# A change to a kernel

A Trainium2 kernel in raw Bass. Each change is traced through the code before it is run; then its result is given, and at the end why.

## The inputs

From the reference program:

~~~python
kernel_name = 'mk_early_fusion_embed_d1_tok_img1024_r4_0df3c2'
~~~

The reference program's inputs, by name, type and shape:

~~~text
x: float32 [4, 3, 96, 96]
x_txt: int32 [4, 512]
L0_tok_cls_token: float32 [1, 1, 256]
L0_tok_cls_pos_embedding: float32 [1, 1, 256]
L0_tok_ln1_g: float32 [768]
L0_tok_ln1_b: float32 [768]
L0_tok_W: float32 [768, 256]
L0_tok_bias: float32 [256]
L0_tok_ln2_g: float32 [256]
L0_tok_ln2_b: float32 [256]
L0_txt_t0: float32 [5000, 256]
L0_txt_t1: float32 [10000, 64]
L0_txt_t2: float32 [10000, 16]
L0_txt_w0: float32 [256, 256]
L0_txt_w1: float32 [64, 256]
L0_txt_w2: float32 [16, 256]
L0_attn_A_log: float32 [256, 16]
L0_attn_D_param: float32 [256]
L0_attn_W_B: float32 [16, 256]
L0_attn_W_C: float32 [16, 256]
L0_attn_W_delta: float32 [256, 256]
L0_attn_b_delta: float32 [256]
L0_ffn_router_w: float32 [8, 256]
L0_ffn_expert_bias: float32 [8]
L0_ffn_w1: float32 [8, 512, 256]
L0_ffn_w3: float32 [8, 512, 256]
L0_ffn_w2: float32 [8, 256, 512]
L0_ffn_sw1: float32 [2, 512, 256]
L0_ffn_sw3: float32 [2, 512, 256]
L0_ffn_sw2: float32 [2, 256, 512]
~~~

## The kernel

This version passes the check below. Parts that the changes do not touch are left out, as marked.

~~~python
import math
from contextlib import ExitStack
import numpy as np
import concourse.bass as bass
from concourse import mybir
FP32 = mybir.dt.float32
BF16 = mybir.dt.bfloat16
I32 = mybir.dt.int32
U32 = mybir.dt.uint32
ALU = mybir.AluOpType
ACT = mybir.ActivationFunctionType
AX = mybir.AxisListType
P = 128
B = 4
IMG, CH, PATCH = 96, 3, 16
HP = IMG // PATCH
NPATCH = HP * HP
PDIM = CH * PATCH * PATCH
PC = PDIM // P
D = 256
DH = D // P
TXT = 512
KT = TXT // P
NIMG = NPATCH + 1
L = NIMG + TXT
TILES = KT + 1
NT = B * TILES
N = 16
R = P // N
GROUPS = D // R
LC = (L + 1) // 2
LP = 2 * LC
HID = 512
E = 8
NSH = 2
TOPK = 2
KD = D // P
KH = HID // P
CUTS = (0, 5000, 15000, 25000)
DIMS = (256, 64, 16)
ECOLS = sum(DIMS)
NOWHERE = 100000.0
EPS = 1e-5
WC = L // 3
NWC = 3
NG = B * GROUPS
TOKENS = B * L
RT = (TOPK * TOKENS + E * (P - 1)) // P
CT = (TOKENS + P - 1) // P
SLOTS = 8
def tile_rows(k):
    return (NIMG, 0) if k == 0 else (P, NIMG + (k - 1) * P)
def schedule():
    def embed(b):
        out = [("etrans", b, 0)]
        for k in range(KT):
            out += [("etrans", b, k + 1)] * (k + 1 < KT) + [("embed", b, k)]
        return out + [("place", b)]
    def xtrans(b):
        return [("xtrans", b, k) for k in range(TILES)]
    def zproj(b):
        return [("zproj", b, h, c) for h in range(DH) for c in range(2)]
    def bcproj(b):
        return [("bcproj", b, w, c) for w in range(2) for c in range(2)]
    def ytrans(b):
        return [("ytrans", b, k) for k in range(TILES)]
    def second(b):
        return [("x2trans", b, k) for k in range(TILES)] + [("logits", b)]
    def hidden(b):
        return [("hidden", b, j, c) for j in range(NSH * KH) for c in range(NWC)]
    def down(b):
        return [("down", b, k) for k in range(TILES)]
    soft = [("abs",), ("exp",), ("log",), ("delta",), ("part1", 0), ("part2", 0), ("dx",), ("part1", 1), ("part2", 1)]
    before = ([("gather", 0)] + [(x, m) for m in range(2) for x in ("image", "imtrans", "immul", "image2")]
              + embed(0) + [("stats1", 0), ("norm1", 0)] + xtrans(0) + zproj(0) + [(x[0], 0) + x[1:] for x in soft[:4]]
              + bcproj(0) + [(x[0], 0) + x[1:] for x in soft[4:]] + [("gather", 1)])
    beside = [[] for _ in range(NG + 8)]
    def spread(items, first, last):
        for n, x in enumerate(items):
            beside[first + n * (last - first) // len(items)].append(x)
    for b in range(B):
        o = b * GROUPS
        if b > 1:
            spread(down(b - 2), o, o + 10)
        if b:
            spread(ytrans(b - 1), o + 4, o + 7)
        if b + 1 < B:
            n = b + 1
            spread(embed(n), o, o + 4)
            beside[o + 5].append(("stats1", n))
            beside[o + 6].append(("norm1", n))
            spread(xtrans(n), o + 7, o + 9)
            spread(zproj(n), o + 9, o + 11)
            spread(bcproj(n), o + 12, o + 15)
            for x, at in zip(soft, (12, 13, 14, 16, 16, 18, 19, 20, 22)):
                beside[o + at].append((x[0], n) + x[1:])
        if b + 2 < B:
            beside[o + 10].append(("gather", b + 2))
        if b:
            beside[o + 7].append(("stats2", b - 1))
            beside[o + 8].append(("norm2", b - 1))
            spread(second(b - 1), o + 10, o + 13)
            spread(hidden(b - 1), o + 13, o + 31)
    spread(down(B - 2), NG, NG + 3)
    after = (ytrans(B - 1) + [("stats2", B - 1), ("norm2", B - 1)] + second(B - 1) + [("route",)]
             + hidden(B - 1) + down(B - 1))
    return before, beside, after
USES_BANK = ("imtrans", "immul", "etrans", "embed", "place", "xtrans", "zproj", "bcproj", "ytrans",
             "x2trans", "logits", "hidden", "down")
def embed_scan_moe(nc, a):
    before, beside, after = schedule()
    order = {}
    for x in before + [y for p in beside for y in p] + after:
        if x[0] in USES_BANK:
            order[x] = len(order)
    norms = {}
    for x in before + [y for p in beside for y in p] + after:
        if x[0] in ("image", "immul", "stats1", "stats2"):
            norms[x] = len(norms) + 1
    def bank_of(x):
        return order[x] % 2
    def turn_of(x):
        return order[x] // 2 + 1
    ctx = ExitStack()
    with ctx:
        def sem(name):
            return ctx.enter_context(nc.semaphore(name))
        def sb(name, shape, dt=FP32, where=ctx):
            return where.enter_context(nc.sbuf_tensor(name, shape, dt))
        h_all = sb("h_all", [P, NT, D])
        x2_all = sb("x2_all", [P, NT, D])
        ident = sb("ident", [P, P])
        ones = sb("ones", [P, P])
        before_me = sb("before_me", [P, P])
        router = sb("router", [P, KD, E])
        ebias = sb("ebias", [1, E])
        logit = sb("logit", [P, NT, E])
        valid = sb("valid", [P, NT])
        desc = sb("desc", [P, NT, E])
        tile_marks = sb("tile_marks", [P, E, CT])
        tile_ids = sb("tile_ids", [1, RT, E])
        keep = sb("keep", [P, E, NT])
# ... lines 143 to 163 left out
        shared_mem = ExitStack()
        w1s = sb("w1s", [P, KD, NSH, HID], where=shared_mem)
        w3s = sb("w3s", [P, KD, NSH, HID], where=shared_mem)
        w2s = sb("w2s", [P, KH, NSH, D], where=shared_mem)
        gated = sb("gated", [P, NSH * KH, L], where=shared_mem)
        x2T = sb("x2T", [P, KD, L], where=shared_mem)
        tanh_h = sb("tanh_h", [P, 2, WC], where=shared_mem)
        silu_h = sb("silu_h", [P, 2, WC], where=shared_mem)
        flat = gated[:, :, :].rearrange("p a b -> p (a b)")
        pair = 2 * NPATCH
        patches = flat[0:pair, 0:2 * PDIM].rearrange("p (m c) -> p m c", m=2)
        w_tok = flat[:, 2 * PDIM:2 * PDIM + PC * D].rearrange("p (c d) -> p c d", c=PC)
        pT = flat[:, 2 * PDIM + PC * D:2 * PDIM + PC * D + 2 * PC * pair].rearrange("p (m c t) -> p m c t", m=2, c=PC)
        scan_mem = ExitStack()
        parts = sb("parts", [P, 2, 3, DH, LP], BF16, scan_mem)
        stack = sb("stack", [96, 2, 2 * 4, LP], BF16, scan_mem)
# ... lines 180 to 185 left out
        ring = sb("ring", [P, SLOTS, LP], where=scan_mem)
        rows = sb("rows", [P, KT * ECOLS], where=scan_mem)
        erow = rows[:, :].rearrange("p (k c) -> p k c", k=KT)
        xn = rows[:, 0:TILES * D].rearrange("p (k c) -> p k c", k=TILES)
        eT = sb("eT", [P, 2, 3, P], where=scan_mem)
        yT = sb("yT", [P, DH, LP], where=scan_mem)
        w_emb = sb("w_emb", [P, 3, D], where=scan_mem)
        w_delta = sb("w_delta", [P, KD, D], where=scan_mem)
        w_bc = sb("w_bc", [P, KD, 2, P], where=scan_mem)
        b_delta = sb("b_delta", [P, DH], where=scan_mem)
        d_par = sb("d_par", [P, DH], where=scan_mem)
        a_neg = sb("a_neg", [P, GROUPS], where=scan_mem)
        sel_f = ring[0:96, 0, 0:4 * P].rearrange("p (i m) -> p i m", i=4)
        sel = sb("sel", [96, 4, P], BF16, scan_mem)
# ... lines 200 to 206 left out
        b1 = sb("b1", [P, PC], where=scan_mem)
        tok_bias = sb("tok_bias", [1, D], where=scan_mem)
        g2, b2, pos = (x2_all[0:pair, NT - 1 - i, :] for i in range(3))
        shift = sb("shift", [pair, 2, NIMG], where=scan_mem)
        cls = sb("cls", [2, D], where=scan_mem)
        cls_put = sb("cls_put", [2, NIMG], where=scan_mem)
        himg = sb("himg", [pair, 2, D], where=scan_mem)
        istat = sb("istat", [pair, 2, 6], where=scan_mem)
        imv = sb("imv", [pair, 2], where=scan_mem)
        scan_mem.close()
        shared_mem.close()
        route_mem = ExitStack()
        ctx.enter_context(route_mem)
        xg = sb("xg", [P, 2, D], where=route_mem)
        xgT = sb("xgT", [P, 2, KD, P], where=route_mem)
        rsilu = sb("rsilu", [P, 2, HID], where=route_mem)
        rgate = sb("rgate", [P, 2, HID], where=route_mem)
        rgT = sb("rgT", [P, 2, KH, P], where=route_mem)
        ry = sb("ry", [P, 2, D], where=route_mem)
        back = sb("back", [P, 4, TOPK, D], where=route_mem)
        used = (2 * D + 2 * KD * P + 6 * HID + 2 * D + 4 * TOPK * D)
        shared_size = KD * NSH * HID * 2 + KH * NSH * D + NSH * KH * L + KD * L + 4 * WC
        sb("filler", [P, shared_size - used + 64], where=route_mem)
        w1r = sb("w1r", [P, KD, E, HID], where=route_mem)
        w3r = sb("w3r", [P, KD, E, HID], where=route_mem)
        w2r = sb("w2r", [P, KH, E, D], where=route_mem)
        sorted_x = nc.dram_tensor("sorted_x", (RT * P, D), FP32).ap()
        sorted_y = nc.dram_tensor("sorted_y", (RT * P, D), FP32).ap()
        psum = ctx.enter_context(nc.psum_tensor("psum", [P, 8, 512], FP32))
        p_delta = psum[:, 0:2, 0:LC]
        p_dx = psum[:, 2:4, 0:LC]
# ... lines 238 to 243 left out
        routed_in = sem("routed_in")
# ... lines 245 to 248 left out
        bank_free = [sem("bank_free0"), sem("bank_free1")]
# ... lines 250 to 265 left out
        spread_delta = sem("spread_delta")
        spread_dx = sem("spread_dx")
        decay_ready = sem("decay_ready")
        bx_ready = sem("bx_ready")
        state_ready = sem("state_ready")
        abs_ready = sem("abs_ready")
        exp_ready = sem("exp_ready")
        silu_ready = sem("silu_ready")
        hc_ready = sem("hc_ready")
        summed = sem("summed")
        y_ready = sem("y_ready")
        x2_ready = sem("x2_ready")
        tanh_ready = sem("tanh_ready")
        var_ready = sem("var_ready")
        rstd_ready = sem("rstd_ready")
        dve_done = sem("dve_done")
        act_done = sem("act_done")
        both_ready = sem("both_ready")
        rank_ready = sem("rank_ready")
# ... lines 285 to 302 left out
        block = ctx.enter_context(nc.Block())
        def taken(eng, x):
            eng.wait_ge(bank_free[bank_of(x)], turn_of(x))
        def all_taken(eng, *last):
            for x in last:
                taken(eng, x)
        def read_by_pe(eng, *last):
            for x in last:
                eng.wait_ge(bank_full[bank_of(x)], turn_of(x))
        def places(visit_scan, visit):
            for x in before:
                visit(x)
            for G, items in enumerate(beside):
                visit_scan(G)
                for x in items:
                    visit(x)
            for x in after:
                visit(x)
        def group(G):
            b, g = divmod(G, GROUPS)
            h, g = divmod(g, GROUPS // DH)
            i, j = divmod(g, 4)
            return b, h, i, j
        IMAGE_LOADS, CONST_LOADS = 5, 20
        RESTACKS = 3 * 4
        @block.sync
        def _(sp):
            sp.dma_start(ids[:, :], a["ids"]).then_inc(ids_in, 16)
            sp.dma_start(patches, a["patches"].rearrange("(m p) c -> p m c", m=2)).then_inc(image_in, 16)
            sp.dma_start(ident[:, :], a["ident"]).then_inc(image_in, 16)
            sp.dma_start(g1[:, :], a["ln1_g"]).then_inc(image_in, 16)
            sp.dma_start(b1[:, :], a["ln1_b"]).then_inc(image_in, 16)
            sp.dma_start(w_tok, a["W"].rearrange("(c p) d -> p c d", p=P)).then_inc(image_in, 16)
            for dst, src in ((w_emb[:, :, :], a["w_emb"]),
                             (tok_bias[:, :], a["tok_bias"]),
# ... lines 338 to 346 left out
                             (desc[:, :, :], a["desc"])):
                sp.dma_start(dst, src).then_inc(const_in, 16)
            for dst, src in ((w1s, a["sw1"]), (w3s, a["sw3"]), (w2s, a["sw2"]),
                             (tile_marks, a["tile_marks"]), (tile_ids, a["tile_ids"]), (keep, a["keep"])):
                sp.dma_start(dst[tuple([slice(None)] * len(dst.shape))], src).then_inc(shared_in, 16)
            sp.wait_ge(zeroed, 1)
            sp.dma_start(sorted_x.rearrange("(j p) d -> p j d", p=P),
                         x2_all[:, 0, :].unsqueeze(1).to_broadcast([P, RT, D])).then_inc(zero_out, 16)
            for b in range(B):
                for h in range(DH):
                    sp.wait_ge(part3, 2 * (b + 1))
                    if b:
                        sp.wait_ge(spread_dx, (b - 1) * GROUPS + (h + 1) * GROUPS // DH)
                    for q in range(3):
                        for j in range(4):
                            sp.dma_start(stack[32 * q:32 * q + 32, :, 4 * h + j, :],
                                         parts[32 * j:32 * j + 32, :, q, h, :]).then_inc(stack_in[h], 16)
            sp.wait_ge(x2_ready, B)
            all_taken(sp, ("ytrans", B - 1, TILES - 2), ("ytrans", B - 1, TILES - 1))
            sp.wait_ge(summed, NG // 4)
            for w, src in ((w1r, a["w1"]), (w3r, a["w3"]), (w2r, a["w2"])):
                for e in range(E):
                    sp.dma_start(w[:, :, e, :], src[:, :, e, :]).then_inc(routed_in, 16)
            all_taken(sp, ("down", B - 1, TILES - 2), ("down", B - 1, TILES - 1))
            sp.wait_ge(scattered, 16 * TOPK * NT)
            for j in range(RT):
                if j >= 2:
                    sp.wait_ge(xgt_full, j - 1)
                sp.dma_start(xg[:, j % 2, :], sorted_x[j * P:(j + 1) * P, :]).then_inc(xg_in[j % 2], 16)
            for t in range(NT):
                b, k = divmod(t, TILES)
                n, c0 = tile_rows(k)
                sp.wait_ge(result_ready, t + 1)
                sp.dma_start(a["out"][b, c0:c0 + n, :], h_all[0:n, t, :]).then_inc(out_done[t % 4], 16)
            for i in range(4):
                sp.wait_ge(out_done[i], 16 * (NT // 4))
        @block.gpsimd
        def _(pool):
            nc.gpsimd.memset(minus_half[:, :], -0.5)
            nc.gpsimd.memset(rows[:, :], 0.0).then_inc(rows_zero, 1)
            pool.wait_ge(rows_zero, 1)
            def scan_part(G):
                pass
            def item(x):
                if x in norms:
                    rows_, cols_ = (pair, 1) if x[0] in ("image", "immul") else (P, TILES)
# ... lines 393 to 395 left out
                elif x[0] == "gather":
# ... lines 397 to 403 left out
                    for k in range(KT):
                        c0 = 0
                        for t in range(3):
                            pool.indirect_dma_start(
                                erow[:, k, c0:c0 + DIMS[t]], None, a[f"t{t}"],
                                bass.IndirectOffsetOnAxis(ap=local[:, t, b * KT + k:b * KT + k + 1], axis=0),
                                bounds_check=CUTS[t + 1] - CUTS[t] - 1, oob_is_err=False).then_inc(rows_in[b], 16)
                            c0 += DIMS[t]
                elif x[0] == "part1":
# ... lines 413 to 423 left out
            for t in range(NT):
                n, _ = tile_rows(t % TILES)
                for k in range(TOPK):
                    pool.indirect_dma_start(
                        sorted_x, bass.IndirectOffsetOnAxis(ap=slot[k][0:n, t:t + 1], axis=0),
                        x2_all[0:n, t, :], None).then_inc(scattered, 16)
            pool.wait_ge(y_out[0], 16 * ((RT + 1) // 2))
            pool.wait_ge(y_out[1], 16 * (RT // 2))
# ... lines 432 to 440 left out
        def _(pe):
            def enter(x):
                n = order[x]
                if n >= 2:
                    pe.wait_ge(bank_free[n % 2], n // 2)
                return fill[n % 2]
            def leave(x, ins):
                ins.then_inc(bank_full[bank_of(x)], 1)
            def scan_part(G):
                if G < NG:
                    b, h, i, j = group(G)
                    if G % (GROUPS // DH) == 0:
                        pe.wait_ge(stack_in[h], 16 * RESTACKS * (b + 1))
                    if G == 0:
                        pe.wait_ge(sel_ready, 1)
                    if G:
                        pe.wait_ge(decay_ready, G)
                    for c in range(2):
                        last = nc.tensor.matmul(p_delta[:, c, :], sel[:, i, :], stack[:, 0, 4 * h + j, c * LC:(c + 1) * LC],
                                                start=True, stop=True)
                    last.then_inc(spread_delta, 1)
                    if G:
                        pe.wait_ge(bx_ready, G)
                    for c in range(2):
                        last = nc.tensor.matmul(p_dx[:, c, :], sel[:, i, :], stack[:, 1, 4 * h + j, c * LC:(c + 1) * LC],
                                                start=True, stop=True)
                    last.then_inc(spread_dx, 1)
                if 6 <= G < NG + 4 and G % 4 == 2:
                    q = G // 4 - 1
                    b, h, i, _ = group(4 * q)
                    pe.wait_ge(hc_ready, 4 * q + 4)
                    if i == 0 and q:
                        pe.wait_ge(y_ready, q // 4)
# ... lines 474 to 479 left out
            def item(x):
# ... lines 481 to 542 left out
                elif kind == "ytrans":
                    b, k = x[1:]
                    n, c0 = tile_rows(k)
                    f = enter(x)
                    pe.wait_ge(y_ready, DH * (b + 1))
                    for h in range(DH):
                        last = nc.tensor.transpose(f[0:n, h * P:(h + 1) * P], yT[:, h, c0:c0 + n], ident[:, :])
# ... lines 550 to 553 left out
                    f = enter(x)
                    pe.wait_ge(x2_ready, b + 1)
                    for h in range(DH):
                        last = nc.tensor.transpose(f[:, h * P:h * P + n], x2_all[0:n, b * TILES + k, h * P:(h + 1) * P],
                                                   ident[0:n, 0:n])
                    leave(x, last)
                elif kind == "logits":
                    b = x[1]
                    f = enter(x)
                    all_taken(pe, ("x2trans", b, TILES - 2), ("x2trans", b, TILES - 1))
                    for k in range(TILES):
                        n, c0 = tile_rows(k)
                        for h in range(KD):
                            nc.tensor.matmul(f[0:n, k * E:(k + 1) * E], x2T[:, h, c0:c0 + n], router[:, h, :],
                                             start=(h == 0), stop=False)
                        last = nc.tensor.matmul(f[0:n, k * E:(k + 1) * E], ones[0:1, 0:n], ebias[:, :], start=False, stop=True)
                    leave(x, last)
                elif kind == "hidden":
                    b, j, c = x[1:]
                    e, m = divmod(j, KH)
                    f = enter(x)
                    if b == 0 and j == 0 and c == 0:
# ... lines 576 to 579 left out
                                                    x2T[:, k, c * WC:(c + 1) * WC], start=(k == 0), stop=(k == KD - 1))
                    leave(x, last)
                elif kind == "down":
                    b, k = x[1:]
                    n, c0 = tile_rows(k)
                    f = enter(x)
                    all_taken(pe, ("hidden", b, NSH * KH - 1, NWC - 2), ("hidden", b, NSH * KH - 1, NWC - 1))
                    for j in range(NSH * KH):
                        e, m = divmod(j, KH)
                        last = nc.tensor.matmul(f[0:n, 0:D], gated[:, j, c0:c0 + n], w2s[:, m, e, :],
                                                start=(j == 0), stop=(j == NSH * KH - 1))
                    leave(x, last)
                elif kind == "route":
                    pe.wait_ge(both_ready, 1)
                    m = both[:, :, :].rearrange("p t e -> p (t e)")
                    nc.tensor.matmul(psum[:, 0, 0:NT * E], before_me[:, :], m, start=True, stop=True)
                    nc.tensor.matmul(psum[:, 1, 0:NT * E], ones[:, :], m, start=True, stop=True).then_inc(rank_ready, 1)
            pe.wait_ge(image_in, 16 * IMAGE_LOADS)
            places(scan_part, item)
            def xtrans(j):
                pe.wait_ge(xg_in[j % 2], 16 * (j // 2 + 1))
                if j:
                    pe.wait_ge(xgT_ready, j)
                for h in range(KD):
                    last = nc.tensor.transpose(psum[:, 0, h * P:(h + 1) * P], xg[:, j % 2, h * P:(h + 1) * P], ident[:, :])
                last.then_inc(xgt_full, 1)
            def up(j):
                pe.wait_ge(xgT_ready, j + 1)
                if j >= 2:
                    pe.wait_ge(rgate_ready, j - 1)
                ex = pe.value_load(tile_expert[0:1, j:j + 1], min_val=0, max_val=E - 1)
                for w, bank in ((w1r, 1 + j % 2), (w3r, 3 + j % 2)):
                    for k in range(KD):
                        last = nc.tensor.matmul(psum[:, bank, :], xgT[:, j % 2, k, :],
                                                w[:, k, bass.ds(ex, 1), :], start=(k == 0), stop=(k == KD - 1))
                    last.then_inc(up_done, 1)
            def gtrans(j):
                pe.wait_ge(rgate_ready, j + 1)
                if j >= 2:
                    pe.wait_ge(rgT_ready, j - 1)
                for m in range(KH):
                    last = nc.tensor.transpose(psum[:, 5 + j % 2, m * P:(m + 1) * P], rgate[:, j % 2, m * P:(m + 1) * P],
                                               ident[:, :])
                last.then_inc(rgt_full, 1)
            def down(j):
                pe.wait_ge(rgT_ready, j + 1)
                if j:
                    pe.wait_ge(ry_ready, j)
                ex = pe.value_load(tile_expert[0:1, j:j + 1], min_val=0, max_val=E - 1)
                for m in range(KH):
                    last = nc.tensor.matmul(psum[:, 7, 0:D], rgT[:, j % 2, m, :], w2r[:, m, bass.ds(ex, 1), :],
                                            start=(m == 0), stop=(m == KH - 1))
                last.then_inc(down_done, 1)
# ... lines 633 to 644 left out
        def _(act):
            steps = [0]
            def link(ins):
                steps[0] += 1
                ins.then_inc(act_done, 1)
                act.wait_ge(act_done, steps[0])
            def full(x):
                act.wait_ge(bank_full[bank_of(x)], turn_of(x))
                return fill[bank_of(x)]
# ... lines 654 to 657 left out
            def scan_part(G):
                if G < NG:
                    b, h, i, j = group(G)
                    act.wait_ge(spread_delta, G + 1)
                    if G >= 2:
                        act.wait_ge(state_ready, G - 1)
                    nc.scalar.activation(decay[:, G % 2, :].rearrange("p (c t) -> p c t", c=2), p_delta, ACT.Exp,
                                         scale=a_neg[:, G % GROUPS:G % GROUPS + 1]).then_inc(decay_ready, 1)
            def item(x):
# ... lines 667 to 690 left out
                elif kind == "zproj":
# ... lines 692 to 695 left out
                    nc.scalar.activation(zed[:, h, c * LC:(c + 1) * LC], f[:, 0:LC], ACT.Identity,
                                         bias=b_delta[:, h:h + 1]).then_inc(bank_free[bank_of(x)], 1)
                elif kind == "abs":
                    b = x[1]
                    all_taken(act, ("zproj", b, 1, 0), ("zproj", b, 1, 1))
                    nc.scalar.activation(aux[:, :, :], zed[:, :, :], ACT.Abs).then_inc(abs_ready, 1)
                elif kind == "exp":
                    act.wait_ge(abs_ready, x[1] + 1)
                    nc.scalar.activation(aux[:, :, :], aux[:, :, :], ACT.Exp, scale=-1.0).then_inc(exp_ready, 1)
                elif kind == "log":
                    act.wait_ge(exp_ready, x[1] + 1)
                    nc.scalar.activation(aux[:, :, :], aux[:, :, :], ACT.Ln, bias=1.0).then_inc(log_ready, 1)
                elif kind == "bcproj":
                    b, w, c = x[1:]
                    f = full(x)
                    if b >= 2:
                        act.wait_ge(hc_ready, (b - 1) * GROUPS)
                    nc.scalar.copy((Bn, Cn)[w][:, b % 2, c * LC:(c + 1) * LC], f[:, 0:LC]).then_inc(bank_free[bank_of(x)], 1)
                elif kind == "part1":
                    b, v = x[1:]
                    act.wait_ge((delta_ready, dx_ready)[v], b + 1)
                    if b and v == 0:
                        for h in range(DH):
                            act.wait_ge(stack_in[h], 16 * RESTACKS * b)
                    nc.scalar.copy(parts[:, v, 0, :, :], zed[:, :, :]).then_inc(part1, 1)
                elif kind == "part2":
                    b, v = x[1:]
                    act.wait_ge(rest1, 2 * b + v + 1)
                    nc.scalar.copy(parts[:, v, 1, :, :], aux[:, :, :]).then_inc(part2, 1)
                elif kind == "x2trans":
                    b, k = x[1:]
                    n, c0 = tile_rows(k)
                    f = full(x)
                    if b and k == 0:
                        read_by_pe(act, ("hidden", b - 1, NSH * KH - 1, NWC - 2), ("hidden", b - 1, NSH * KH - 1, NWC - 1))
                    nc.scalar.copy(x2T[:, :, c0:c0 + n],
                                   f[:, 0:2 * P].rearrange("p (h t) -> p h t", h=2)[:, :, 0:n]).then_inc(bank_free[bank_of(x)], 1)
                elif kind == "logits":
                    b = x[1]
                    f = full(x)
                    act.wait_ge(zeroed, 1)
                    nc.scalar.copy(logit[0:NIMG, b * TILES, :], f[0:NIMG, 0:E])
                    nc.scalar.copy(logit[:, b * TILES + 1:(b + 1) * TILES, :],
                                   f[:, E:TILES * E].rearrange("p (k e) -> p k e", e=E)).then_inc(bank_free[bank_of(x)], 1)
                elif kind == "hidden":
                    b, j, c = x[1:]
                    f = full(x)
                    n = (b * NSH * KH + j) * NWC + c
                    if n >= 2:
                        act.wait_ge(silu_ready, n - 1)
                    nc.scalar.activation(tanh_h[:, n % 2, :], f[:, 0:WC], ACT.Tanh, scale=0.5).then_inc(tanh_ready, 1)
                elif kind == "route":
                    act.wait_ge(gap_ready, 1)
                    nc.scalar.activation(gate[1][:, :], gate[1][:, :], ACT.Exp).then_inc(gap_exp, 1)
            places(scan_part, item)
            for j in range(RT + 1):
                if j < RT:
                    act.wait_ge(xgt_full, j + 1)
                    if j >= 2:
                        act.wait_ge(up_done, 2 * (j - 1))
                    nc.scalar.copy(xgT[:, j % 2, :, :].rearrange("p c t -> p (c t)"), psum[:, 0, 0:D]).then_inc(xgT_ready, 1)
                if j >= 1:
                    if j >= 2:
                        y = j - 2
                        act.wait_ge(down_done, y + 1)
                        if y >= 2:
                            act.wait_ge(y_out[y % 2], 16 * (y // 2))
                        nc.scalar.copy(ry[:, y % 2, :], psum[:, 7, 0:D]).then_inc(ry_ready, 1)
                        act.wait_ge(ry_ready, y + 1)
                        act.dma_start(sorted_y[y * P:(y + 1) * P, :], ry[:, y % 2, :]).then_inc(y_out[y % 2], 16)
# ... lines 766 to 772 left out
            act.wait_ge(y_out[y % 2], 16 * (y // 2))
            nc.scalar.copy(ry[:, y % 2, :], psum[:, 7, 0:D]).then_inc(ry_ready, 1)
            act.wait_ge(ry_ready, y + 1)
            act.dma_start(sorted_y[y * P:(y + 1) * P, :], ry[:, y % 2, :]).then_inc(y_out[y % 2], 16)
        @block.vector
        def _(dve):
            steps = [0]
            def link(ins):
                steps[0] += 1
                ins.then_inc(dve_done, 1)
                dve.wait_ge(dve_done, steps[0])
            def full(x):
                dve.wait_ge(bank_full[bank_of(x)], turn_of(x))
                return fill[bank_of(x)]
            v = nc.vector
# ... lines 788 to 803 left out
            def scan_part(G):
                if G < NG:
                    b, h, i, j = group(G)
                    if G % GROUPS == 0:
                        all_taken(dve, ("bcproj", b, 1, 0), ("bcproj", b, 1, 1))
                    dve.wait_ge(spread_dx, G + 1)
                    if G >= SLOTS:
                        dve.wait_ge(summed, (G - SLOTS) // 4 + 1)
                    v.tensor_tensor(ring[:, G % SLOTS, :].rearrange("p (c t) -> p c t", c=2), p_dx,
                                    Bn[:, b % 2, :].rearrange("p (c t) -> p c t", c=2), ALU.mult).then_inc(bx_ready, 1)
                if 1 <= G <= NG:
                    s = G - 1
                    dve.wait_ge(decay_ready, s + 1)
                    dve.wait_ge(bx_ready, s + 1)
                    r = ring[:, s % SLOTS, :]
                    v.tensor_tensor_scan(r, decay[:, s % 2, :], r, 0.0, ALU.mult, ALU.add).then_inc(state_ready, 1)
                if 2 <= G <= NG + 1:
                    s = G - 2
                    dve.wait_ge(state_ready, s + 1)
                    r = ring[:, s % SLOTS, :]
                    v.tensor_tensor(r, r, Cn[:, (s // GROUPS) % 2, :], ALU.mult).then_inc(hc_ready, 1)
                if G >= 19 and (G - 19) % 16 == 0:
                    n = (G - 19) // 16
                    b, h = divmod(n, DH)
                    dve.wait_ge(summed, 4 * (n + 1))
                    if b:
                        read_by_pe(dve, ("ytrans", b - 1, TILES - 2), ("ytrans", b - 1, TILES - 1))
                    v.scalar_tensor_tensor(yT[:, h, :].rearrange("p (c t) -> p c t", c=2),
                                           xT[:, b % 2, h, :].rearrange("p (c t) -> p c t", c=2), d_par[:, h:h + 1], p_y,
                                           ALU.mult, ALU.add).then_inc(y_ready, 1)
            def stats(src):
                for k in range(TILES):
                    last = v.bn_stats(stat[:, k, :], src[:, k, :])
                link(last)
                for k in range(TILES):
                    last = v.bn_aggr(mv[:, k, :], stat[:, k, :])
                link(last)
                v.tensor_scalar(var_eps[:, :], mv[:, :, 1], EPS, None, ALU.add).then_inc(var_ready, 1)
            def norm(dst, src, turn):
                dve.wait_ge(rstd_ready, turn)
                for k in range(TILES):
                    last = v.tensor_scalar(dst[:, k, :], src[:, k, :], mv[:, k, 0:1], rstd[:, k:k + 1],
                                           ALU.subtract, ALU.mult)
                return last
            def item(x):
                kind = x[0]
                if kind == "image":
# ... lines 851 to 856 left out
                    link(v.bn_aggr(imv[:, :], istat[:, :, :].rearrange("p a b -> p (a b)")))
                    v.tensor_scalar(var_eps[0:pair, 0:1], imv[:, 1:2], EPS, None, ALU.add).then_inc(var_ready, 1)
                    dve.wait_ge(rstd_ready, norms[x])
                    v.tensor_scalar(patches[:, m, :], patches[:, m, :], imv[:, 0:1], rstd[0:pair, 0:1],
                                    ALU.subtract, ALU.mult).then_inc(patch_ready, 1)
                elif kind == "imtrans":
                    m = x[1]
                    f = full(x)
                    src = f[:, 0:PC * pair].rearrange("p (c t) -> p c t", c=PC)
                    v.tensor_tensor(pT[:, m, :, :], src, g1[:, :].unsqueeze(2).to_broadcast([P, PC, pair]),
                                    ALU.mult).then_inc(bank_free[bank_of(x)], 1)
                    taken(dve, x)
                    v.tensor_tensor(pT[:, m, :, :], pT[:, m, :, :], b1[:, :].unsqueeze(2).to_broadcast([P, PC, pair]),
# ... lines 870 to 879 left out
                elif kind == "image2":
# ... lines 881 to 884 left out
                    link(v.tensor_tensor(himg[:, m, :], himg[:, m, :], b2, ALU.add))
                    v.tensor_tensor(himg[:, m, :], himg[:, m, :], pos, ALU.add).then_inc(himg_ready, 1)
                elif kind == "stats1":
                    b = x[1]
# ... lines 889 to 897 left out
                elif kind == "dx":
                    b = x[1]
                    dve.wait_ge(rest1, 2 * b + 1)
                    dve.wait_ge(part3, 2 * b + 1)
                    v.tensor_tensor(zed[:, :, :], zed[:, :, :], xT[:, b % 2, :, :], ALU.mult).then_inc(dx_ready, 1)
                elif kind == "ytrans":
                    b, k = x[1:]
                    n, _ = tile_rows(k)
                    f = full(x)
                    t = b * TILES + k
                    v.tensor_tensor(h_all[0:n, t, :], h_all[0:n, t, :], f[0:n, 0:D], ALU.add).then_inc(bank_free[bank_of(x)], 1)
                elif kind == "stats2":
                    b = x[1]
# ... lines 911 to 914 left out
                    if b == 0:
                        dve.wait_ge(zero_out, 16)
                    norm(x2_all[:, b * TILES:(b + 1) * TILES, :],
                         h_all[:, b * TILES:(b + 1) * TILES, :], norms[("stats2", b)]).then_inc(x2_ready, 1)
                elif kind == "hidden":
                    b, j, c = x[1:]
                    f = full(x)
                    n = (b * NSH * KH + j) * NWC + c
                    dve.wait_ge(tanh_ready, n + 1)
                    if b and j == 0 and c == 0:
                        read_by_pe(dve, ("down", b - 1, TILES - 2), ("down", b - 1, TILES - 1))
                    v.scalar_tensor_tensor(silu_h[:, n % 2, :], tanh_h[:, n % 2, :], 1.0, f[:, 0:WC],
                                           ALU.add, ALU.mult).then_inc(silu_ready, 1)
                    dve.wait_ge(silu_ready, n + 1)
                    v.scalar_tensor_tensor(gated[:, j, c * WC:(c + 1) * WC], f[:, WC:2 * WC], 0.5, silu_h[:, n % 2, :],
                                           ALU.mult, ALU.mult).then_inc(bank_free[bank_of(x)], 1)
                elif kind == "down":
                    b, k = x[1:]
                    n, _ = tile_rows(k)
                    f = full(x)
                    t = b * TILES + k
                    v.tensor_tensor(h_all[0:n, t, :], h_all[0:n, t, :], f[0:n, 0:D], ALU.add).then_inc(bank_free[bank_of(x)], 1)
                elif kind == "route":
                    route()
            def route():
# ... lines 940 to 955 left out
                v.tensor_tensor(both[:, :, :], both[:, :, :], valid[:, :].unsqueeze(2).to_broadcast([P, NT, E]),
                                ALU.mult).then_inc(both_ready, 1)
                dve.wait_ge(gap_exp, 1)
                link(v.tensor_scalar(gate[0][:, :], gate[1][:, :], 1.0, None, ALU.add))
# ... lines 960 to 1003 left out
def position_table():
    f = np.float32
    y, x = np.meshgrid(np.arange(HP), np.arange(HP), indexing="ij")
    omega = np.arange(D // 4, dtype=f) / f(D // 4 - 1)
    omega = f(1.0) / np.power(f(10000.0), omega)
    y = y.reshape(-1)[:, None].astype(f) * omega[None, :]
    x = x.reshape(-1)[:, None].astype(f) * omega[None, :]
    return np.concatenate((np.sin(x), np.cos(x), np.sin(y), np.cos(y)), axis=1).astype(f)
# ... lines 1012 to 1024 left out
    sel = np.zeros((96, 4, P), f)
# ... lines 1026 to 1043 left out
def layout(x, x_txt, **w):
# ... lines 1045 to 1061 left out
    a["w_delta"] = t["W_delta"].T.reshape(KD, P, D).transpose(1, 0, 2)
    bc = np.stack([t["W_B"], t["W_C"]]).transpose(2, 0, 1).reshape(KD, P, 2, N)
    a["w_bc"] = np.repeat(bc.transpose(1, 0, 2, 3), R, axis=3)
    a["b_delta"] = t["b_delta"].reshape(DH, P).T
    a["d_par"] = t["D_param"].reshape(DH, P).T
    a["router"] = t["router_w"].T.reshape(KD, P, E).transpose(1, 0, 2)
    a["ebias"] = t["expert_bias"].reshape(1, E)
    for n in ("w1", "w3", "sw1", "sw3"):
        v = t[n]
        a[n] = v.transpose(2, 0, 1).reshape(KD, P, v.shape[0], HID).transpose(1, 0, 2, 3)
    for n in ("w2", "sw2"):
        v = t[n]
        a[n] = v.transpose(2, 0, 1).reshape(KH, P, v.shape[0], D).transpose(1, 0, 2, 3)
    return a
def kernel(**inputs):
# ... lines 1077 to 1088 left out
    for name, v in arrays.items():
        feed[f"in_{name}"] = v
        a[name] = nc.dram_tensor(f"in_{name}", v.shape, _mybir.dt.from_np(v.dtype), kind="ExternalInput").ap()
    a["out"] = nc.dram_tensor("out", (B, L, D), FP32, kind="ExternalOutput").ap()
# ... lines 1093 to 1096 left out
~~~

## The check

Each version is built for the chip and then run in the instruction-level simulator with its race detector on. The run must end, and the outputs must be finite and agree with the reference within bounds. A version can fail by a data race, a semaphore race, a deadlock, NaN or inf, wrong values, a read of memory that it has not written, or a refusal by the build. The simulator fills memory that was never written with NaN and refuses most reads of bytes that still belong to an earlier tile.

## Change 1, to the kernel above

~~~diff
--- before.py
+++ after.py
@@ -43,6 +43,7 @@
 EPS = 1e-5
 WC = L // 3
 NWC = 3
+UPS = 2
 NG = B * GROUPS
 TOKENS = B * L
 RT = (TOPK * TOKENS + E * (P - 1)) // P
@@ -65,7 +66,7 @@
     def ytrans(b):
         return [("ytrans", b, k) for k in range(TILES)]
     def second(b):
-        return [("x2trans", b, k) for k in range(TILES)] + [("logits", b)]
+        return [("x2trans", b, k) for k in range(TILES)] + [("scores", b, 0), ("scores", b, 1), ("logits", b)]
     def hidden(b):
         return [("hidden", b, j, c) for j in range(NSH * KH) for c in range(NWC)]
     def down(b):
@@ -106,7 +107,7 @@
              + hidden(B - 1) + down(B - 1))
     return before, beside, after
 USES_BANK = ("imtrans", "immul", "etrans", "embed", "place", "xtrans", "zproj", "bcproj", "ytrans",
-             "x2trans", "logits", "hidden", "down")
+             "x2trans", "scores", "logits", "hidden", "down")
 def embed_scan_moe(nc, a):
     before, beside, after = schedule()
     order = {}
@@ -133,7 +134,7 @@
         ones = sb("ones", [P, P])
         before_me = sb("before_me", [P, P])
         router = sb("router", [P, KD, E])
-        ebias = sb("ebias", [1, E])
+        ebias = sb("ebias", [E, 1])
         logit = sb("logit", [P, NT, E])
         valid = sb("valid", [P, NT])
         desc = sb("desc", [P, NT, E])
@@ -167,7 +168,8 @@
         w2s = sb("w2s", [P, KH, NSH, D], where=shared_mem)
         gated = sb("gated", [P, NSH * KH, L], where=shared_mem)
         x2T = sb("x2T", [P, KD, L], where=shared_mem)
-        tanh_h = sb("tanh_h", [P, 2, WC], where=shared_mem)
+        up_h = sb("up_h", [P, UPS, 2, WC], where=shared_mem)
+        tanh_h = sb("tanh_h", [P, UPS, WC], where=shared_mem)
         silu_h = sb("silu_h", [P, 2, WC], where=shared_mem)
         flat = gated[:, :, :].rearrange("p a b -> p (a b)")
         pair = 2 * NPATCH
@@ -189,6 +191,7 @@
         xn = rows[:, 0:TILES * D].rearrange("p (k c) -> p k c", k=TILES)
         eT = sb("eT", [P, 2, 3, P], where=scan_mem)
         yT = sb("yT", [P, DH, LP], where=scan_mem)
+        scoreT = yT[0:E, 0, :]
         w_emb = sb("w_emb", [P, 3, D], where=scan_mem)
         w_delta = sb("w_delta", [P, KD, D], where=scan_mem)
         w_bc = sb("w_bc", [P, KD, 2, P], where=scan_mem)
@@ -210,7 +213,7 @@
         shift = sb("shift", [pair, 2, NIMG], where=scan_mem)
         cls = sb("cls", [2, D], where=scan_mem)
         cls_put = sb("cls_put", [2, NIMG], where=scan_mem)
-        himg = sb("himg", [pair, 2, D], where=scan_mem)
+        himg = x2_all[0:pair, NT - 5:NT - 3, :]
         istat = sb("istat", [pair, 2, 6], where=scan_mem)
         imv = sb("imv", [pair, 2], where=scan_mem)
         scan_mem.close()
@@ -225,7 +228,7 @@
         ry = sb("ry", [P, 2, D], where=route_mem)
         back = sb("back", [P, 4, TOPK, D], where=route_mem)
         used = (2 * D + 2 * KD * P + 6 * HID + 2 * D + 4 * TOPK * D)
-        shared_size = KD * NSH * HID * 2 + KH * NSH * D + NSH * KH * L + KD * L + 4 * WC
+        shared_size = KD * NSH * HID * 2 + KH * NSH * D + NSH * KH * L + KD * L + (2 + 3 * UPS) * WC
         sb("filler", [P, shared_size - used + 64], where=route_mem)
         w1r = sb("w1r", [P, KD, E, HID], where=route_mem)
         w3r = sb("w3r", [P, KD, E, HID], where=route_mem)
@@ -275,7 +278,7 @@
         summed = sem("summed")
         y_ready = sem("y_ready")
         x2_ready = sem("x2_ready")
-        tanh_ready = sem("tanh_ready")
+        gated_ready = sem("gated_ready")
         var_ready = sem("var_ready")
         rstd_ready = sem("rstd_ready")
         dve_done = sem("dve_done")
@@ -309,13 +312,15 @@
         def read_by_pe(eng, *last):
             for x in last:
                 eng.wait_ge(bank_full[bank_of(x)], turn_of(x))
-        def places(visit_scan, visit):
+        def places(visit_scan, visit, visit_end=None):
             for x in before:
                 visit(x)
             for G, items in enumerate(beside):
                 visit_scan(G)
                 for x in items:
                     visit(x)
+                if visit_end:
+                    visit_end(G)
             for x in after:
                 visit(x)
         def group(G):
@@ -356,7 +361,7 @@
                 for h in range(DH):
                     sp.wait_ge(part3, 2 * (b + 1))
                     if b:
-                        sp.wait_ge(spread_dx, (b - 1) * GROUPS + (h + 1) * GROUPS // DH)
+                        sp.wait_ge(spread_delta, (b - 1) * GROUPS + (h + 1) * GROUPS // DH)
                     for q in range(3):
                         for j in range(4):
                             sp.dma_start(stack[32 * q:32 * q + 32, :, 4 * h + j, :],
@@ -365,6 +370,8 @@
             all_taken(sp, ("ytrans", B - 1, TILES - 2), ("ytrans", B - 1, TILES - 1))
             sp.wait_ge(summed, NG // 4)
             for w, src in ((w1r, a["w1"]), (w3r, a["w3"]), (w2r, a["w2"])):
+                if w is w2r:
+                    taken(sp, ("logits", B - 1))
                 for e in range(E):
                     sp.dma_start(w[:, :, e, :], src[:, :, e, :]).then_inc(routed_in, 16)
             all_taken(sp, ("down", B - 1, TILES - 2), ("down", B - 1, TILES - 1))
@@ -454,17 +461,18 @@
                     if G == 0:
                         pe.wait_ge(sel_ready, 1)
                     if G:
+                        pe.wait_ge(bx_ready, G)
+                    for c in range(2):
+                        last = nc.tensor.matmul(p_dx[:, c, :], sel[:, i, :], stack[:, 1, 4 * h + j, c * LC:(c + 1) * LC],
+                                                start=True, stop=True)
+                    last.then_inc(spread_dx, 1)
+                    if G:
                         pe.wait_ge(decay_ready, G)
                     for c in range(2):
                         last = nc.tensor.matmul(p_delta[:, c, :], sel[:, i, :], stack[:, 0, 4 * h + j, c * LC:(c + 1) * LC],
                                                 start=True, stop=True)
                     last.then_inc(spread_delta, 1)
-                    if G:
-                        pe.wait_ge(bx_ready, G)
-                    for c in range(2):
-                        last = nc.tensor.matmul(p_dx[:, c, :], sel[:, i, :], stack[:, 1, 4 * h + j, c * LC:(c + 1) * LC],
-                                                start=True, stop=True)
-                    last.then_inc(spread_dx, 1)
+            def scan_sums(G):
                 if 6 <= G < NG + 4 and G % 4 == 2:
                     q = G // 4 - 1
                     b, h, i, _ = group(4 * q)
@@ -557,16 +565,22 @@
                         last = nc.tensor.transpose(f[:, h * P:h * P + n], x2_all[0:n, b * TILES + k, h * P:(h + 1) * P],
                                                    ident[0:n, 0:n])
                     leave(x, last)
+                elif kind == "scores":
+                    b, c = x[1:]
+                    w = (LC, L - LC)[c]
+                    f = enter(x)
+                    all_taken(pe, ("x2trans", b, TILES - 2), ("x2trans", b, TILES - 1))
+                    for h in range(KD):
+                        last = nc.tensor.matmul(f[0:E, 0:w], router[:, h, :], x2T[:, h, c * LC:c * LC + w],
+                                                start=(h == 0), stop=(h == KD - 1))
+                    leave(x, last)
                 elif kind == "logits":
                     b = x[1]
                     f = enter(x)
-                    all_taken(pe, ("x2trans", b, TILES - 2), ("x2trans", b, TILES - 1))
+                    all_taken(pe, ("scores", b, 0), ("scores", b, 1))
                     for k in range(TILES):
                         n, c0 = tile_rows(k)
-                        for h in range(KD):
-                            nc.tensor.matmul(f[0:n, k * E:(k + 1) * E], x2T[:, h, c0:c0 + n], router[:, h, :],
-                                             start=(h == 0), stop=False)
-                        last = nc.tensor.matmul(f[0:n, k * E:(k + 1) * E], ones[0:1, 0:n], ebias[:, :], start=False, stop=True)
+                        last = nc.tensor.transpose(f[0:n, k * E:(k + 1) * E], scoreT[:, c0:c0 + n], ident[0:E, 0:E])
                     leave(x, last)
                 elif kind == "hidden":
                     b, j, c = x[1:]
@@ -583,7 +597,7 @@
                     b, k = x[1:]
                     n, c0 = tile_rows(k)
                     f = enter(x)
-                    all_taken(pe, ("hidden", b, NSH * KH - 1, NWC - 2), ("hidden", b, NSH * KH - 1, NWC - 1))
+                    pe.wait_ge(gated_ready, NSH * KH * NWC * (b + 1))
                     for j in range(NSH * KH):
                         e, m = divmod(j, KH)
                         last = nc.tensor.matmul(f[0:n, 0:D], gated[:, j, c0:c0 + n], w2s[:, m, e, :],
@@ -595,7 +609,7 @@
                     nc.tensor.matmul(psum[:, 0, 0:NT * E], before_me[:, :], m, start=True, stop=True)
                     nc.tensor.matmul(psum[:, 1, 0:NT * E], ones[:, :], m, start=True, stop=True).then_inc(rank_ready, 1)
             pe.wait_ge(image_in, 16 * IMAGE_LOADS)
-            places(scan_part, item)
+            places(scan_part, item, scan_sums)
             def xtrans(j):
                 pe.wait_ge(xg_in[j % 2], 16 * (j // 2 + 1))
                 if j:
@@ -730,6 +744,14 @@
                         read_by_pe(act, ("hidden", b - 1, NSH * KH - 1, NWC - 2), ("hidden", b - 1, NSH * KH - 1, NWC - 1))
                     nc.scalar.copy(x2T[:, :, c0:c0 + n],
                                    f[:, 0:2 * P].rearrange("p (h t) -> p h t", h=2)[:, :, 0:n]).then_inc(bank_free[bank_of(x)], 1)
+                elif kind == "scores":
+                    b, c = x[1:]
+                    w = (LC, L - LC)[c]
+                    f = full(x)
+                    if c == 0:
+                        all_taken(act, ("ytrans", b, TILES - 2), ("ytrans", b, TILES - 1))
+                    nc.scalar.activation(scoreT[:, c * LC:c * LC + w], f[0:E, 0:w], ACT.Identity,
+                                         bias=ebias[:, :]).then_inc(bank_free[bank_of(x)], 1)
                 elif kind == "logits":
                     b = x[1]
                     f = full(x)
@@ -741,9 +763,10 @@
                     b, j, c = x[1:]
                     f = full(x)
                     n = (b * NSH * KH + j) * NWC + c
-                    if n >= 2:
-                        act.wait_ge(silu_ready, n - 1)
-                    nc.scalar.activation(tanh_h[:, n % 2, :], f[:, 0:WC], ACT.Tanh, scale=0.5).then_inc(tanh_ready, 1)
+                    if n >= UPS:
+                        act.wait_ge(gated_ready, n - UPS + 1)
+                    nc.scalar.activation(tanh_h[:, n % UPS, :], f[:, 0:WC], ACT.Tanh, scale=0.5)
+                    nc.scalar.copy(up_h[:, n % UPS, :, :].rearrange("p a c -> p (a c)"), f[:, 0:2 * WC]).then_inc(bank_free[bank_of(x)], 1)
                 elif kind == "route":
                     act.wait_ge(gap_ready, 1)
                     nc.scalar.activation(gate[1][:, :], gate[1][:, :], ACT.Exp).then_inc(gap_exp, 1)
@@ -827,7 +850,7 @@
                     b, h = divmod(n, DH)
                     dve.wait_ge(summed, 4 * (n + 1))
                     if b:
-                        read_by_pe(dve, ("ytrans", b - 1, TILES - 2), ("ytrans", b - 1, TILES - 1))
+                        read_by_pe(dve, ("ytrans", b - 1, TILES - 2), ("ytrans", b - 1, TILES - 1), ("logits", b - 1))
                     v.scalar_tensor_tensor(yT[:, h, :].rearrange("p (c t) -> p c t", c=2),
                                            xT[:, b % 2, h, :].rearrange("p (c t) -> p c t", c=2), d_par[:, h:h + 1], p_y,
                                            ALU.mult, ALU.add).then_inc(y_ready, 1)
@@ -918,16 +941,15 @@
                          h_all[:, b * TILES:(b + 1) * TILES, :], norms[("stats2", b)]).then_inc(x2_ready, 1)
                 elif kind == "hidden":
                     b, j, c = x[1:]
-                    f = full(x)
+                    taken(dve, x)
                     n = (b * NSH * KH + j) * NWC + c
-                    dve.wait_ge(tanh_ready, n + 1)
                     if b and j == 0 and c == 0:
                         read_by_pe(dve, ("down", b - 1, TILES - 2), ("down", b - 1, TILES - 1))
-                    v.scalar_tensor_tensor(silu_h[:, n % 2, :], tanh_h[:, n % 2, :], 1.0, f[:, 0:WC],
+                    v.scalar_tensor_tensor(silu_h[:, n % 2, :], tanh_h[:, n % UPS, :], 1.0, up_h[:, n % UPS, 0, :],
                                            ALU.add, ALU.mult).then_inc(silu_ready, 1)
                     dve.wait_ge(silu_ready, n + 1)
-                    v.scalar_tensor_tensor(gated[:, j, c * WC:(c + 1) * WC], f[:, WC:2 * WC], 0.5, silu_h[:, n % 2, :],
-                                           ALU.mult, ALU.mult).then_inc(bank_free[bank_of(x)], 1)
+                    v.scalar_tensor_tensor(gated[:, j, c * WC:(c + 1) * WC], up_h[:, n % UPS, 1, :], 0.5, silu_h[:, n % 2, :],
+                                           ALU.mult, ALU.mult).then_inc(gated_ready, 1)
                 elif kind == "down":
                     b, k = x[1:]
                     n, _ = tile_rows(k)
@@ -1065,7 +1087,7 @@
     a["b_delta"] = t["b_delta"].reshape(DH, P).T
     a["d_par"] = t["D_param"].reshape(DH, P).T
     a["router"] = t["router_w"].T.reshape(KD, P, E).transpose(1, 0, 2)
-    a["ebias"] = t["expert_bias"].reshape(1, E)
+    a["ebias"] = t["expert_bias"].reshape(E, 1)
     for n in ("w1", "w3", "sw1", "sw3"):
         v = t[n]
         a[n] = v.transpose(2, 0, 1).reshape(KD, P, v.shape[0], HID).transpose(1, 0, 2, 3)
~~~

### Trace

1. Hunks in order.
   - `UPS = 2`. `second` gains `("scores", b, 0/1)`, and `USES_BANK` gains "scores".
   - `ebias` becomes [8,1]. `up_h` [P,2,2,183] is new and `tanh_h` is sized by UPS.
   - `scoreT = yT[0:8,0,:]`. `himg` moves to `x2_all` slots 15:17. `shared_size` follows. `gated_ready` replaces `tanh_ready`.
   - `places` gets an end hook. sp's stack wait changes from `spread_dx` to `spread_delta`, and the w2r load waits on `logits(3)`.
   - PE: dx before delta, sums after the items, new `scores`, `logits` by transpose, `down` waits on `gated_ready`.
   - ACT: new `scores`; `hidden` copies both halves out and frees the bank. DVE: the yT write also waits on logits; `hidden` reads SBUF. The host reshapes `ebias`.

2. Sizes: NIMG=37, L=549, TILES=5, NT=20, LC=275, LP=550, WC=183, GROUPS=32, NG=128, pair=72. Scores widths are 275 and 274, so the columns are 0:275 and 275:549, all of x2T. The output f[0:8,0:275] is 1100 bytes, inside one 2 KiB bank.

3. Do bank numbers stay consistent? `order` is built from the same lists, so each scores item takes an order number. It is filled once by `leave` and freed once by ACT's activation. A bank's next fill waits `bank_free[n % 2], n // 2`, so free number t always precedes fill t+1. Increments from ACT (hidden) and DVE (down) on one semaphore are therefore chained through PE, and a `taken` wait is monotone. No ambiguous count arises.

4. Scores operands. `router[:, h, :]` [128,8] is stationary and `x2T` [128,w] moving, giving [8,w], with start at h=0 and stop at h=1. The wait is `all_taken` on the last two x2trans, both freed by ACT copies. The earlier copies precede them on ACT, whose queue is strict FIFO. The bias `ebias[:, :]` is [8,1] on the same partitions 0..7, and the host array is (8,1). Its DMA line is among lines left out, as is any direct ACT wait on `const_in`. The previous version read the bias on PE; ACT reads it only after bank fills that depend on constants.

5. Logits: `transpose(f[0:n, 8k:8k+8], scoreT[:, c0:c0+n], ident[0:8,0:8])`. Input [8,n], output [n,8]. k=0 has n=37, and k=4 reads 421:549. Column 549 of scoreT is not written and not read. Five transposes share a bank: each may clear flag bits, but the Trainium skill's PSUM page says packed transposes are fine because nothing accumulates. ACT's reads f[0:37,0:8] and f[:,8:40] are exactly the written parts.

6. Can scoreT trample y data? scores(b,0) on ACT waits for the last two ytrans(b) to be freed, so PE has finished reading yT; scores(b,1) follows on ACT. PE reads scoreT after both scores are freed. DVE rewrites yT for b+1 at G=19+32(b+1), waiting on `("logits", b - 1)` in its own numbering, meaning the previous batch's bank_full. For b=0 that is G=51, while logits(0) sits near G=44. The hazards in both directions are closed.

7. The last batch's scoreT lives after sp starts w1r and w3r. Do those cover yT? Relative to the end of shared memory, w1r is about 256..33024, w3r reaches 65792 and w2r 98560. Printed scan tensors before yT: parts 13200, stack 17600, ring 17600, rows 5376, eT 3072, total 56848, plus lines 180-185. Those six lines are left out. The names used with no printed allocation (xT 8800, zed, aux, Bn, Cn, decay at 4400 each) would put yT at 87648..92048, within w2r. Only 8944 bytes are needed to clear w3r. If they are placed so, the guard `taken(sp, ("logits", B - 1))` covers the w2r write. The exact address remains unprinted.

8. Overlay of shared memory: up_h 4 WC, tanh 2 WC and silu 2 WC make 8 WC, and `2 + 3 * UPS` is 8. The filler's extra 256 bytes exceeds rounding of these rows. SBUF grows 2928 bytes and loses himg's 2048, a net 880 on the scan layout. Allocations in lines 143-163 and 200-206 prevent an exact total.

9. himg: slots 15 and 16; g2, b2 and pos occupy 19, 18 and 17. image2 writes it before place(0). The last reader, place(3), is in embed(3), G=64..68. Batch 3's norm2 writes slots 15..19 only in `after`. norm2(2) writes 10..14, and the zero DMA reads slot 0. Disjoint and ordered.

10. Hidden pipeline. n=0,1: ACT does not wait. It writes tanh_h and up_h slot n, then frees the bank. DVE's `taken(dve, x)` follows the copy, and tanh precedes the copy on ACT's FIFO. n=2: ACT waits gated_ready 1, so gated 0 has read slot 0. n=95: it waits 94, meaning items 0..93 are done, and slot 1 was last used by 93. DVE still waits `silu_ready, n + 1` before reading silu. Could UPS=2 close a cycle? ACT item n waits for DVE item n-2, earlier in both lists, while DVE waits only for ACT item n. No cycle.

11. down(b) waits gated_ready 24(b+1): 24, 48, 72, 96. There are 8·3 increments per batch, all from DVE. hidden(b+1) on DVE waits for down(b)'s last two fills before overwriting gated. Both DVE instructions now have two SBUF inputs starting at partition 0, which avoids the quadrant hazard.

12. Swapped scan matmuls. At G, PE waits bx_ready G, writes p_dx, waits decay_ready G, writes p_delta. DVE's bx for G-1 needs only spread_dx G; ACT's decay for G-1 needs spread_delta G and state_ready G-2. All point backwards. stack is read by dx and then delta, so spread_delta is the later completion. The Trainium skill's TensorE page says matmuls complete in program order. For b=1, h=0, sp waits 16 and overwrites only groups already read by both.

13. Moving sums: can the ring starve? q=0 now runs at the end of G=6 and DVE needs summed 1 at G=8. The items at G=6 rely on other engines' work up to G=6. q=3 runs at the end of 18, and DVE needs 4 at 19. q=4 at 22 needs y_ready 1, made at 19. q=31 runs at the end of 130 after the down(2) items; DVE performs those before scan_part(131), which needs 32. ytrans(0) at G=36 needs y_ready 2 from G=35, which needs q=7 at the end of 34. Every wait is satisfied from earlier positions.

14. Does another use of `tanh_ready` survive? None is printed; the route lines are partly left out. Numerically, adding the bias in fp32 on ACT instead of as a rank-one matmul changes only rounding.

15. Weighing: no fault is established. The riskiest new access is scoreT inside yT, closed by `all_taken(act, ("ytrans", ...))`, by the added `("logits", b - 1)` read wait, and by the w2r guard for the last batch. Residual risk lies in the unprinted offset in step 7, the space total and a possible leftover name. The forecast is a pass.

Verdict before the run: it passes the check (chance of passing: 87 in 100).

### Result

The version passed the check.

## Why change 1 passed

A near version failed with a data race:

~~~text
RaceCondition: Single-core race (core 0)
WRITE(w2r) without proper synchronization with prior op READ(yT) which is PE instruction #1522, but this WRITE is only synchronized with PE instructions through #1507. The current op is SDMA packets on HWDGE queue of SP (qSPDynamicHW) engines 0,1,2,3,4,5,6,7,8,9,10,11,12,13,14,15 (#150 on engine 0).
Prior Instruction I-3056 :  PE Matmult wait:S[bank_free1]>=115 out=[dt.float32@psum_set+3072:[[4096, 37], [1, 8]]] in=[dt.float32@ident_set:[[128, 8], [1, 8]], dt.float32@yT_set:[[1100, 8], [1, 37]]] start_tensor_calc=True stop_tensor_calc=True is_transpose=True tile_size=(32, 64) tile_position=(0, 0) 
[cut]
~~~

From that version to this one:

~~~diff
--- before.py
+++ after.py
@@ -371,4 +371,6 @@
             sp.wait_ge(summed, NG // 4)
             for w, src in ((w1r, a["w1"]), (w3r, a["w3"]), (w2r, a["w2"])):
+                if w is w2r:
+                    taken(sp, ("logits", B - 1))
                 for e in range(E):
                     sp.dma_start(w[:, :, e, :], src[:, :, e, :]).then_inc(routed_in, 16)
~~~

The easiest place to break is the last batch's score buffer. `scoreT = yT[0:E, 0, :]` keeps part of `yT` in use after `ytrans`: ACT writes scores there, and PE transposes them for `logits`. The routed weights are loaded over the scan memory. Before those loads, sp waits for `x2_ready`, the last two `ytrans` items and `summed`. None of these covers the later score writes or the `logits` reads.

The near version lacked `taken(sp, ("logits", B - 1))`. Its message names WRITE(w2r) against READ(yT), a PE transpose with 8 input partitions and 37 columns. That fits tile 0 of `logits`, likely for batch 3. The write was ordered only through PE instruction #1507, while the read is #1522.

The added wait asks for the bank to be freed. ACT frees it by its copy out of the bank, after `bank_full`, which PE's last transpose increments. PE had itself waited for both `scores` items to be freed. One wait therefore orders both the writes and the reads of `scoreT` before w2r. Waiting only at `w is w2r` is enough if `yT` lies clear of w1r and w3r, which the pass supports. The rule, that a WRITE and a prior READ of overlapping bytes need an ordering between them, comes from the message. The yT wait on `("logits", b - 1)` protects earlier batches.

On a chip. No chip run of this version is shown, and a pass in the simulator leaves that open.

The trace in hindsight. The forecast was right. Step 7 decided it: it placed `yT` inside w2r and named the guard, though it rested on the order and sizes of left-out allocations. The near version's message confirms that w2r overlaps `yT`, and the pass settles for this check that w1r and w3r need no such wait. It also settles the space total of step 8, the unprinted load of `ebias` in step 4 and the possible leftover `tanh_ready` of step 14.

Step 12 is false in "DVE's bx for G-1 needs only spread_dx G": `scan_part` also waits for `summed` once the group number reaches 8, and for two `bcproj` items when it is a multiple of 32. Step 13 checks the `summed` wait, and the `bcproj` items come earlier in the lists, so the conclusion stands. Step 10 is false in the same way in "DVE waits only for ACT item n": at `j == 0 and c == 0` of every batch after the first, DVE also waits for the last two `down(b - 1)` fills, as step 11 says. Those come earlier in the lists, so there is still no cycle. In step 9 the items of embed(3) fall at G=64..67, since `spread` never reaches its end; nothing rests on that.

To carry over. When a change makes a scratch view of an old buffer and so lengthens its life, check every later buffer laid over the same bytes, and that its load waits for the last reader of the view, not for the last reader of the old contents.
